# A change to a kernel

A Trainium2 kernel in raw Bass. Each change is traced through the code before it is run; then its result is given, and at the end why.

## The inputs

From the reference program:

~~~python
kernel_name = 'mk_xattn_ffn_d1_seqx_r4_1186a9'
~~~

The reference program's inputs, by name, type and shape:

~~~text
x: float32 [8, 256, 256]
ctx_1024: float32 [8, 77, 256]
mask_BxSxS2_ik1: int32 [8, 256, 77]
L0_xattn_gamma: float32 [256]
L0_xattn_beta: float32 [256]
L0_ffn_w_gate: float32 [256, 8]
L0_ffn_w_gate_up: float32 [8, 256, 2048]
L0_ffn_w_down: float32 [8, 1024, 256]
~~~

## The kernel

This version passes the check below. Parts that the changes do not touch are left out, as marked.

~~~python
from contextlib import ExitStack
import concourse.bass as bass
from concourse import mybir
F32 = mybir.dt.float32
F32R = mybir.dt.float32r
BF16 = mybir.dt.bfloat16
F16 = mybir.dt.float16
I32 = mybir.dt.int32
ALU = mybir.AluOpType
ACT = mybir.ActivationFunctionType
X = mybir.AxisListType.X
P = 128
OFF = -1e36
LOWEST = -3e38
TINY = 1.2e-38
EPS = 1e-5
def block_count(tokens, experts):
    return (2 * tokens - experts) // P + experts
def build(nc, x, ctx, mask, gamma, beta, w_gate, w_gate_up, w_down, out):
    B, S, D = x.shape
    T = ctx.shape[1]
    E, _, F2 = w_gate_up.shape
    F = F2 // 2
    KD = D // P
    TOK = B * S
    NT = TOK // P
    TPB = S // P
    NBLK = block_count(TOK, E)
    HALF = F // 2
    CH = HALF // P
    TE = T + E
    PIECE = 4 * D
    PIECES = (KD * F2 + F // P * D) // PIECE
    GU = KD * F2 // PIECE
    RAW = 3
    ROW = D + E
    BY_ACT = NT - 1
    MASKED = -2.0 ** 119
    ROUND = 1.5 * 2.0 ** 30
    QUOTA = 2
    PAIRS = B // 2
    FULL = TOK // P
    REGION = FULL * P
    VAL = D + 1 + E
    EPS_COL = 16.0 * EPS ** 0.5
    COLS = NBLK + FULL + 1
    GROUPS = [range(0, 4), range(4, 8), range(8, NT - 2), range(NT - 2, NT)]
# ... lines 48 to 53 left out
    rows_d = nc.dram_tensor("rows_d", (TOK + 1 + P, ROW), F32).ap()
    rows_t = rows_d[1:TOK + 1, :].rearrange("(b p j) d -> p b (j d)", b=B, j=TPB)
    with ExitStack() as stack:
        def sb(name, shape, dt=F32):
            return stack.enter_context(nc.sbuf_tensor(name, shape, dt))
        def sem(name):
            return stack.enter_context(nc.semaphore(name))
        ident = sb("ident", [P, P])
        before = sb("before", [P, P], BF16)
# ... lines 63 to 164 left out
        def place_sel(t):
            return (place_early if t < NT // 2 else place_late)[:, 2 * t % NT:2 * t % NT + 2, :]
        ban = sb("ban", [P, NT, T], BF16)
        bank = [stack.enter_context(nc.psum_tensor(f"bank{i}", [P, 512], F32)) for i in range(8)]
# ... lines 169 to 184 left out
        def over_e(ap, n):
            return ap.unsqueeze(2).to_broadcast([P, n, E])
        def over_t(ap, n):
            return ap.unsqueeze(1).to_broadcast([P, n, E])
        def tiles(b):
            return slice(TPB * b, TPB * (b + 1))
        def span(g):
            return slice(g[0], g[-1] + 1)
# ... lines 193 to 295 left out
        def arrival(b, s):
            return 8 * (b - s) + 16
        def later(b, n):
            return not isinstance(b, int) or b >= n
        def split_high(eng, c):
            eng.wait_ge(raw_in, 16 * (c + 1))
            eng.activation(w2[:, bass.ds(c % (2 * PIECES), 1), :, 0, :].rearrange("p a g d -> p (a g) d"),
                           raw[:, bass.ds(c % RAW, 1)].rearrange("p a g d -> p (a g) d"), ACT.Copy).then_inc(w_hi, 1)
        def split_low(eng, c):
            eng.wait_ge(w_hi, c + 1)
            piece = w2[:, bass.ds(c % (2 * PIECES), 1)]
            eng.tensor_tensor(piece[:, :, :, 1, :].rearrange("p a g d -> p (a g) d"),
                              raw[:, bass.ds(c % RAW, 1)].rearrange("p a g d -> p (a g) d"),
                              piece[:, :, :, 0, :].rearrange("p a g d -> p (a g) d").bitcast(F32),
                              ALU.subtract).then_inc(w_lo, 1)
        def pieces_due(eng, b):
            lo = eng.value_load(split_t[0:1, bass.ds(b, 1)], min_val=PIECES, max_val=PIECES * E)
            hi = eng.value_load(split_t[0:1, bass.ds(b + 1, 1)], min_val=PIECES, max_val=PIECES * E)
            return lo, hi
        def split_due(eng, pieces, split):
            lo, hi = pieces
            with eng.If(lo < hi):
                with eng.Fori(lo, hi) as c:
                    split(eng, c)
# ... lines 320 to 322 left out
            def load_x(b):
                sp.dma_start(x_sb[:, tiles(b), 0:D], x_t[:, b]).then_inc(x_in[b], 16)
# ... lines 325 to 358 left out
            sp.dma_start(out[TOK:TOK + P, :], empty[:, 0:D]).then_inc(spare_out, 16)
            for b in range(B):
                if b < B - 1:
                    sp.wait_ge(x1_set, b + 1)
                else:
                    sp.wait_ge(x1_last, 1)
                if b == B - 1:
                    sp.wait_ge(z_last, TPB)
                sp.dma_start(rows_t[:, b, :], x_sb[:, tiles(b), :].rearrange("p j d -> p (j d)")).then_inc(rows_out, 16)
                sp.dma_start(out_t[:, b], x_sb[:, tiles(b), 0:D]).then_inc(x1_out, 16)
                if 4 <= b < 4 + PIECES - RAW:
                    load_piece(0, RAW + b - 4)
            with sp.Fori(1, E) as e:
                for i in range(PIECES):
                    load_piece(e, i)
        @block.gpsimd
        def _(pool):
            pool.memset(ident[:], 0.0).then_inc(zeroed, 1)
            pool.memset(before[:], 0.0).then_inc(zeroed, 1)
            pool.memset(ident_b[:], 0.0).then_inc(zeroed, 1)
            pool.memset(up_to[:], 1.0).then_inc(zeroed, 1)
            pool.memset(least[:], 0.0).then_inc(zeroed, 1)
            pool.memset(ones[:], 1.0).then_inc(const, 1)
            pool.memset(ones_f[:], 1.0).then_inc(const, 1)
            pool.memset(neg_half[:], -0.5).then_inc(const, 1)
            pool.wait_ge(zeroed, 5)
            pool.affine_select(out=ident[:], in_=ident[:], compare_op=ALU.not_equal, fill=1.0, base=0,
                               pattern=[[-1, P]], channel_multiplier=1).then_inc(const, 1)
            def x_rstd(i):
                pool.wait_ge(var1, i + 1)
                pool.tensor_tensor(rstd[:, 4 * i:4 * (i + 1)], var_eps[:, 4 * i:4 * (i + 1)], neg_half[:, 0:4],
                                   ALU.pow).then_inc(rstd1, 1)
            def scales(b):
                pool.wait_ge(squared, TPB * (b + 1))
                pool.tensor_tensor(att_scale[:, tiles(b)], att_var[:, tiles(b)], neg_half[:, 0:TPB], ALU.pow).then_inc(att_scale_set, 1)
            def x1(b):
                pool.wait_ge(scaled_set, TPB * (b + 1))
                pool.wait_ge(x_gate_set, b + 1)
                pool.tensor_tensor(x_sb[:, tiles(b), :], scaled[:, b % 2], x_sb[:, tiles(b), :], ALU.add).then_inc(x1_set, 1)
            pool.affine_select(out=ident_b[:], in_=ident_b[:], compare_op=ALU.not_equal, fill=1.0, base=0,
                               pattern=[[-1, P]], channel_multiplier=1).then_inc(const, 1)
            pool.affine_select(out=before[:], in_=before[:], compare_op=ALU.is_ge, fill=1.0, base=0,
                               pattern=[[-1, P]], channel_multiplier=1).then_inc(const, 1)
            pool.memset(vals[:, :, 0:1], EPS_COL).then_inc(eps_col_set, 1)
            pool.affine_select(out=up_to[:], in_=up_to[:], compare_op=ALU.is_ge, fill=0.0, base=0,
                               pattern=[[1, E], [-1, E]], channel_multiplier=0).then_inc(const, 1)
            pool.affine_select(out=least[:], in_=least[:], compare_op=ALU.is_ge, fill=TINY, base=-1,
                               pattern=[[1, E], [-1, E]], channel_multiplier=0).then_inc(const, 1)
            pool.iota(neg_count[:], pattern=[[-1, P]], base=0, channel_multiplier=0,
                      allow_small_or_imprecise_dtypes=True).then_inc(const, 1)
            pool.iota(count_hi[:], pattern=[[P, P]], base=int(ROUND), channel_multiplier=0,
                      allow_small_or_imprecise_dtypes=True).then_inc(const, 1)
            pool.memset(begin[:], 0.0).then_inc(begin_set, 1)
            pool.wait_ge(begin_set, 1)
            pool.iota(begin[:, 0:NT * E].rearrange("p (n e) -> p n e", e=E), pattern=[[0, NT], [REGION // P, E]], base=0,
                      channel_multiplier=0, allow_small_or_imprecise_dtypes=True).then_inc(begin_set, 1)
            pool.iota(number[:].rearrange("p (b j) -> p b j", j=TPB), pattern=[[S, B], [1, TPB]], base=1, channel_multiplier=TPB,
                      allow_small_or_imprecise_dtypes=True).then_inc(const, 1)
            pool.iota(neg_number[:].rearrange("p (b j) -> p b j", j=TPB), pattern=[[-S, B], [-1, TPB]], base=-1,
                      channel_multiplier=-TPB, allow_small_or_imprecise_dtypes=True).then_inc(const, 1)
            pool.memset(gamma_b[:, D:ROW], 1.0).then_inc(const, 1)
            pool.iota(spare_no[:], pattern=[[0, 1]], base=TOK + 1, channel_multiplier=1,
                      allow_small_or_imprecise_dtypes=True).then_inc(const, 1)
            pool.iota(warm_i[:], pattern=[[0, 1]], base=0, channel_multiplier=1).then_inc(warm_i_set, 1)
            pool.iota(block_start[:], pattern=[[P, NBLK]], base=0, channel_multiplier=0,
                      allow_small_or_imprecise_dtypes=True).then_inc(const, 1)
            pool.memset(packed[:], 0.0).then_inc(packed_zero, 1)
            pool.memset(empty[:], 0.0).then_inc(empty_set, 1)
            pool.wait_ge(const, 15)
            pool.wait_ge(centred_set, 1)
            pool.tensor_copy(ctxT[:, :, :, T:TE], wg_sb[:, :, 0, :].unsqueeze(1).to_broadcast([P, B, KD, E])).then_inc(ctxw_set, 1)
            x_rstd(0)
            x_rstd(1)
            scales(0)
            x_rstd(2)
            x1(0)
            scales(1)
            x_rstd(3)
            for b in range(2, B):
                x1(b - 1)
                scales(b)
            def gather(b, at):
                if b >= 2:
                    pool.wait_ge(tokT_ps, b - 1)
                    pool.wait_ge(lead_set, b - 1)
                pool.indirect_dma_start(
                    out=tok[:, b % 2, :], out_offset=None,
                    in_=rows_d, in_offset=bass.IndirectOffsetOnAxis(ap=at, axis=0)).then_inc(tok_in[b % 2], 16)
            def add_beta(b):
                pool.wait_ge(beta_in, 16)
                pool.wait_ge(tok_in[b % 2], arrival(b, b % 2))
                pool.tensor_tensor(tok[:, b % 2, 0:D], tok[:, b % 2, 0:D], beta_b[:], ALU.add).then_inc(tok_beta, 1)
            def row_scale(b):
                pool.wait_ge(row_var_set, b + 1)
                s = b % 2
                pool.tensor_tensor(row_rstd[:, s:s + 1], row_var[:, s:s + 1], neg_half[:, 0:1], ALU.pow).then_inc(row_rstd_set, 1)
            def add(b):
                pool.wait_ge(y_set, b + 1)
                if b > 0:
                    pool.wait_ge(added, 16 * b)
                pool.indirect_dma_start(
                    out=out, out_offset=bass.IndirectOffsetOnAxis(ap=out_i[:, b:b + 1], axis=0),
                    in_=y_sb[:, b % 2, :], in_offset=None, compute_op=ALU.add).then_inc(added, 16)
            pool.wait_ge(rows_spare, 32)
            pool.wait_ge(warm_i_set, 1)
            pool.indirect_dma_start(
                out=warm_row[:], out_offset=None,
                in_=w_gate, in_offset=bass.IndirectOffsetOnAxis(ap=warm_i[:, 0:1], axis=0)).then_inc(warm_in, 16)
            pool.wait_ge(rows_out, 16 * B)
            pool.wait_ge(gather_0_set, 1)
            gather(0, gather_0[:, 0:1])
            row_scale(0)
            pool.wait_ge(gather_set, 1)
            gather(1, gather_i[:, 1:2])
            pool.wait_ge(tok_beta, 1)
            add_beta(1)
            row_scale(1)
            gather(2, gather_i[:, 2:3])
            add_beta(2)
            row_scale(2)
            pool.wait_ge(warm_in, 16)
            pool.wait_ge(out_set, 1)
            pool.wait_ge(x1_out, 16 * B)
            pool.wait_ge(spare_out, 16)
            for b in range(1, NBLK):
                if b + 2 < NBLK:
                    gather(b + 2, gather_i[:, b + 2:b + 3])
                    add_beta(b + 2)
                add(b - 1)
                if b + 2 < NBLK:
                    row_scale(b + 2)
            add(NBLK - 1)
            pool.wait_ge(added, 16 * NBLK)
        @block.vector
        def _(dve):
            done = {route: 0, tables: 0, index: 0}
            def after(chain):
                dve.wait_ge(chain, done[chain])
            def step(chain, ins):
                ins.then_inc(chain, 1)
                done[chain] += 1
            def ctx_means(i, b0, b1):
                dve.wait_ge(ctx_in[min(i, 1)], 16)
                dve.tensor_reduce(ctx_sum[:, b0:b1], vals[:, b0:b1, 1:D + 1], X, ALU.add).then_inc(ctx_sum_set, 1)
                dve.wait_ge(ctx_sum_set, i + 1)
                dve.tensor_scalar(ctx_mean[:, b0:b1], ctx_sum[:, b0:b1], -1.0 / D, None, ALU.mult).then_inc(ctx_mean_set, 1)
            def bans(i, b0, b1):
                dve.wait_ge(mask_in[i], 16)
                part = slice(TPB * b0, TPB * b1)
                dve.tensor_scalar(ban[:, part, :], cap[:, part, :].bitcast(I32), 0.0, MASKED, ALU.is_equal, ALU.mult).then_inc(ban_set, 1)
            def x_stats(i):
                four = slice(4 * i, 4 * (i + 1))
                for t in range(4 * i, 4 * (i + 1)):
                    if t % TPB == 0:
                        dve.wait_ge(x_in[t // TPB], 16)
                    dve.bn_stats(stats[:, t, :], x_sb[:, t, 0:D]).then_inc(stats1, 1)
                for t in range(4 * i, 4 * (i + 1)):
                    dve.wait_ge(stats1, t + 1)
                    dve.bn_aggr(mv[:, t, :], stats[:, t, :]).then_inc(mv1, 1)
                dve.wait_ge(mv1, 4 * (i + 1))
                dve.tensor_scalar(var_eps[:, four], mv[:, four, 1], EPS, None, ALU.add).then_inc(var1, 1)
            def masked_logits(b):
                dve.wait_ge(logit_ps, b + 1)
                dve.tensor_reduce(most[:, tiles(b)], ps_logit[b % 2][:, :, 0:T], X, ALU.max).then_inc(most_set, 1)
                dve.wait_ge(bias_set, 1)
                dve.tensor_tensor(x_gate[:, tiles(b), :], ps_logit[b % 2][:, :, T:TE], over_t(bias_g[:], TPB),
                                  ALU.add).then_inc(x_gate_set, 1)
                dve.wait_ge(most_set, b + 1)
                dve.wait_ge(rstd1, b // 2 + 1)
                dve.scalar_tensor_tensor(out=neg_max[:, tiles(b)], in0=most[:, tiles(b)], scalar=-1.0, in1=rstd[:, tiles(b)],
                                         op0=ALU.mult, op1=ALU.mult).then_inc(masked, 1)
            def last_gates():
                b = B - 1
                dve.wait_ge(att_scale_set, b + 1)
                dve.wait_ge(att_ps, TPB * (b + 1))
                dve.wait_ge(x_gate_set, b + 1)
                for t in range(TPB * b, TPB * (b + 1)):
                    dve.scalar_tensor_tensor(out=z[:, t, :], in0=ps_att[t % 3][:, D + 1:VAL], scalar=att_scale[:, t:t + 1],
                                             in1=x_gate[:, t, :], op0=ALU.mult, op1=ALU.add).then_inc(z_last, 1)
            def scaled_values(b, j):
                t = TPB * b + j
                dve.wait_ge(gamma_in, 16)
                dve.wait_ge(att_scale_set, b + 1)
                dve.wait_ge(att_ps, t + 1)
                if b >= 2:
                    dve.wait_ge(x1_set, b - 1)
                dve.scalar_tensor_tensor(out=scaled[:, b % 2, j, :], in0=ps_att[t % 3][:, 1:VAL], scalar=att_scale[:, t:t + 1],
                                         in1=gamma_b[:], op0=ALU.mult, op1=ALU.mult).then_inc(scaled_set, 1)
            def choose(g):
                n, part = len(g), span(g)
                zs = z[:, part, :]
                if g[-1] < NT - TPB:
                    dve.wait_ge(x1_set, g[-1] // TPB + 1)
                else:
                    dve.wait_ge(z_last, TPB)
                step(route, dve.tensor_tensor(versus[:, 0:n], zs.unsqueeze(2).to_broadcast([P, n, E, E]),
                                              zs.unsqueeze(3).to_broadcast([P, n, E, E]), ALU.subtract))
                after(route)
                step(route, dve.tensor_tensor(beaten[:, 0:n], versus[:, 0:n], least[:].unsqueeze(1).to_broadcast([P, n, E, E]),
                                              ALU.is_ge))
                after(route)
                step(route, dve.tensor_reduce(losses[:, part, :], beaten[:, 0:n], X, ALU.add))
                after(route)
                dve.tensor_scalar(chosen[:, part, :], losses[:, part, :], 1.5, None, ALU.is_lt).then_inc(chosen_set, 1)
            def slots(i, g):
                n, part = len(g), span(g)
                dve.wait_ge(chosen_set, i + 1)
                dve.wait_ge(rank_ps, i + 1)
                dve.tensor_tensor(slot_c[:, part, :], ps_rank[:, part, :], chosen[:, part, :], ALU.mult).then_inc(rank_read, 1)
                dve.wait_ge(rank_read, i + 1)
                step(route, dve.tensor_reduce(slot[:, part, 1], slot_c[:, part, :], X, ALU.max))
                step(route, dve.tensor_reduce(both[:, part], slot_c[:, part, :], X, ALU.add))
                after(route)
                step(route, dve.tensor_tensor(slot[:, part, 0], both[:, part], slot[:, part, 1], ALU.subtract))
                after(route)
                step(route, dve.tensor_scalar(hi[:, part, :], slot[:, part, :], 0.5 - P / 2, ROUND, ALU.add, ALU.add))
                after(route)
                dve.scalar_tensor_tensor(out=neg_lo[:, part, :], in0=hi[:, part, :], scalar=-ROUND, in1=slot[:, part, :],
                                         op0=ALU.add, op1=ALU.subtract).then_inc(parts_set, 1)
            def select(g):
                n, part = len(g), span(g)
                after(route)
                dve.tensor_tensor(token_sel[:, 2 * g[0]:2 * (g[-1] + 1), :].rearrange("p (n c) q -> p n c q", c=2),
                                  count_hi[:].unsqueeze(1).unsqueeze(1).to_broadcast([P, n, 2, P]),
                                  hi[:, part, :].unsqueeze(3).to_broadcast([P, n, 2, P]), ALU.is_equal).then_inc(token_set, 1)
            def last_places():
                dve.wait_ge(parts_set, len(GROUPS))
                for t in range(BY_ACT, NT):
                    for c in range(2):
                        dve.tensor_scalar(place_sel(t)[:, c, :], neg_count[:], neg_lo[:, t, c:c + 1], number[:, t:t + 1], ALU.is_equal, ALU.mult
                                          ).then_inc(last_place, 1)
            def row_stats(b, s, e):
                own = tok[:, s, bass.ds(D + e, 1)]
                if isinstance(b, int) and b == 0:
                    dve.wait_ge(tok_in[0], 16)
                    dve.wait_ge(beta_in, 16)
                    dve.tensor_tensor(tok[:, 0, 0:D], tok[:, 0, 0:D], beta_b[:], ALU.add).then_inc(tok_beta, 1)
                dve.wait_ge(tok_beta, b + 1)
                dve.bn_stats(row_stat[:, s, :], tok[:, s, 0:D]).then_inc(row_stats_set, 1)
                dve.max(top[:, s, :], tok[:, s, D:ROW]).then_inc(top_set, 1)
                dve.wait_ge(row_stats_set, b + 1)
                if not isinstance(b, int):
                    dve.sem_inc(row_seen, 1)
                dve.bn_aggr(row_mv[:, s, :], row_stat[:, s, :]).then_inc(row_mv_set, 1)
                dve.wait_ge(top_set, b + 1)
                dve.tensor_scalar(other[:, s:s + 1], own, top[:, s, 0:1], top[:, s, 1:2], ALU.subtract, ALU.subtract).then_inc(other_set, 1)
                dve.wait_ge(row_mv_set, b + 1)
                dve.tensor_scalar(tok[:, s, 0:D], tok[:, s, 0:D], row_mv[:, s, 0:1], None, ALU.subtract).then_inc(tok_set, 1)
                if later(b, 2):
                    dve.wait_ge(row_rstd_set, b - 1)
                dve.tensor_scalar(row_var[:, s:s + 1], row_mv[:, s, 1:2], EPS, None, ALU.add).then_inc(row_var_set, 1)
                dve.wait_ge(other_set, b + 1)
                dve.tensor_scalar(lead[:, s:s + 1], own, other[:, s:s + 1], 0.5, ALU.add, ALU.mult).then_inc(lead_set, 1)
            ends_row = ends[0:1, 0:E - 1].unsqueeze(1).to_broadcast([1, NBLK, E - 1])
            def block_experts():
                after(tables)
                start_row = block_start[:].unsqueeze(2).to_broadcast([1, NBLK, E - 1])
                step(tables, dve.tensor_tensor(past[:], start_row, ends_row, ALU.is_ge))
                after(tables)
                step(tables, dve.tensor_reduce(expert_f[:], past[:], X, ALU.add))
                after(tables)
                step(tables, dve.tensor_copy(expert_t[:], expert_f[:]))
            ctx_means(0, 0, 2)
            dve.wait_ge(colsum_ps, 1)
            dve.scalar_tensor_tensor(out=wg_sb[:, :, 0, :], in0=ps_colsum.unsqueeze(1).to_broadcast([P, KD, E]), scalar=-1.0 / D,
                                     in1=w_gate_sb[:], op0=ALU.mult, op1=ALU.add).then_inc(centred_set, 1)
            dve.wait_ge(centred_set, 1)
            dve.wait_ge(cols_in, 32 * KD)
            dve.scalar_tensor_tensor(out=wg_sb[:, :, 1, :], in0=wg_sb[:, :, 0, :], scalar=16.0,
                                     in1=gamma_c[:].unsqueeze(2).to_broadcast([P, KD, E]), op0=ALU.mult, op1=ALU.mult).then_inc(wg_set, 1)
            dve.tensor_tensor(wg_sb[:, :, 2, :], wg_sb[:, :, 0, :], beta_c[:].unsqueeze(2).to_broadcast([P, KD, E]),
                              ALU.mult).then_inc(wg_set, 1)
            ctx_means(1, 2, 4)
            bans(0, 0, 2)
            x_stats(0)
            dve.wait_ge(bias_ps, 1)
            dve.tensor_copy(bias_g[:], ps_bias).then_inc(bias_set, 1)
            masked_logits(0)
            ctx_means(2, 4, B)
            bans(1, 2, B)
            for i in range(B + 1):
                if i >= 2:
                    scaled_values(i - 2, 0)
                    scaled_values(i - 2, 1)
                if i + 1 < B:
                    masked_logits(i + 1)
                if i < 3:
                    x_stats(i + 1)
                if 3 <= i < 6:
                    split_low(dve, i - 3)
                if i == 5:
                    choose(GROUPS[0])
                if i == 6:
                    choose(GROUPS[1])
                if i == 7:
                    slots(0, GROUPS[0])
                    select(GROUPS[0])
            slots(1, GROUPS[1])
            select(GROUPS[1])
            choose(GROUPS[2])
            last_gates()
            scaled_values(B - 1, 0)
            scaled_values(B - 1, 1)
            slots(2, GROUPS[2])
            choose(GROUPS[3])
            dve.wait_ge(scaled_set, NT)
            dve.tensor_tensor(x_sb[:, tiles(B - 1), 0:D], scaled[:, (B - 1) % 2, :, 0:D], x_sb[:, tiles(B - 1), 0:D], ALU.add).then_inc(x1_last, 1)
            select(GROUPS[2])
            slots(3, GROUPS[3])
            select(GROUPS[3])
            last_places()
            step(tables, dve.tensor_scalar(count_up[:], ps_count, float(P - 1), None, ALU.add))
            after(tables)
            step(tables, dve.tensor_scalar(blocks_i[:], count_up[:], P.bit_length() - 1, None, ALU.arith_shift_right))
            dve.wait_ge(token_ps, len(GROUPS))
            step(index, dve.tensor_scalar(spare_0[:], ps_token[:, 0:1], 0.0, spare_no[:], ALU.is_equal, ALU.mult))
            after(index)
            dve.tensor_tensor(gather_0[:], ps_token[:, 0:1], spare_0[:], ALU.add).then_inc(gather_0_set, 1)
            after(tables)
            step(tables, dve.tensor_scalar(padded[:], blocks_i[:], float(P), float(P), ALU.mult, ALU.max))
            after(tables)
            step(tables, dve.tensor_tensor(cum_part[:], up_to[:], padded[:].unsqueeze(1).to_broadcast([P, E, E]), ALU.mult))
            after(tables)
            step(tables, dve.tensor_reduce(ends[:], cum_part[:], X, ALU.add))
            after(tables)
            step(tables, dve.tensor_tensor(start_f[:], ends[:], padded[:], ALU.subtract))
            after(tables)
            dve.tensor_scalar(start_i[:], start_f[:], 1.0 / P, None, ALU.mult).then_inc(start_set, 1)
            block_experts()
            split_low(dve, 3)
            row_stats(0, 0, 0)
            def tok_low(b, s):
                dve.wait_ge(tokT_hi_set, b + 1)
                dve.tensor_tensor(tokT_lo[:, s], ps_tokT.rearrange("p (k c) -> p k c", k=KD), tokT_hi[:, s].bitcast(F32),
                                  ALU.subtract).then_inc(tokT_lo_set, 1)
            def gate_half(b, s, h):
                dve.wait_ge(gated_set, 2 * b + h + 1)
                if later(b, 1):
                    dve.wait_ge(aT_ps, 2 * b + h - 1)
                dve.scalar_tensor_tensor(out=act[:, h, :], in0=ps_u[h][:, :], scalar=row_rstd[:, s:s + 1], in1=gated[:, h, :],
                                         op0=ALU.mult, op1=ALU.mult).then_inc(act_set, 1)
            def act_low(b, h):
                dve.wait_ge(aT_hi_set, 2 * b + h + 1)
                dve.tensor_tensor(aT_lo[:, h], ps_aT[h][:, :].rearrange("p (k c) -> p k c", k=CH), aT_hi[:, h].bitcast(F32),
                                  ALU.subtract).then_inc(aT_lo_set, 1)
            def weighted(b, s):
                dve.wait_ge(share_beta_set, b + 1)
                dve.wait_ge(down_done, 2 * b + 2)
                if later(b, 1):
                    dve.wait_ge(y_set, b)
                dve.scalar_tensor_tensor(out=y_low[:], in0=ps_y[:, D:2 * D], scalar=share_at[:, s:s + 1], in1=share_beta[:, s, :],
                                         op0=ALU.mult, op1=ALU.add).then_inc(y_low_set, 1)
                if later(b, 2):
                    dve.wait_ge(added, 16 * (b - 1))
                dve.wait_ge(y_low_set, b + 1)
                dve.scalar_tensor_tensor(out=y_sb[:, s, :], in0=ps_y[:, 0:D], scalar=share_at[:, s:s + 1],
                                         in1=y_low[:], op0=ALU.mult, op1=ALU.add).then_inc(y_set, 1)
            def expert_of(b):
                return dve.value_load(expert_t[0:1, bass.ds(b, 1)], min_val=0, max_val=E - 1)
            def experts(b, s, last=False, ahead=True):
                gate_half(b, s, 0)
                act_low(b - 1, 1)
                if not last:
                    tok_low(b + 1, 1 - s)
                    pieces = pieces_due(dve, b)
                gate_half(b, s, 1)
# ... lines 725 to 756 left out
            step(tables, dve.tensor_tensor(due[:, 0, :], due[:, 0, :], due[:, 1, :], ALU.add))
            after(tables)
            step(tables, dve.tensor_tensor(due[:, 0, 0:NBLK - 1], due[:, 0, 0:NBLK - 1], due[:, 3, 1:NBLK], ALU.max))
            after(tables)
            step(tables, dve.tensor_tensor(split_t[:, 1:NBLK + 1], due[:, 0, :], due[:, 2, :], ALU.min))
            after(tables)
            dve.memset(split_t[:, 0:1], PIECES).then_inc(tables_set, 1)
            gate_half(0, 0, 0)
            row_stats(1, 1, expert_of(1))
            tok_low(1, 1)
            gate_half(0, 0, 1)
            act_low(0, 0)
            split_low(dve, PIECES - 1)
            row_stats(2, 0, expert_of(2))
            split_due(dve, pieces_due(dve, 0), split_low)
            experts(1, 1)
            experts(2, 0)
            with dve.Fori(1, NBLK // 2 - 1) as i:
                experts(2 * i + 1, 1)
                experts(2 * i + 2, 0)
            experts(NBLK - 2, 1, ahead=False)
            experts(NBLK - 1, 0, last=True, ahead=False)
            act_low(NBLK - 1, 1)
            weighted(NBLK - 1, 0)
        @block.scalar
        def _(act_e):
            act_e.dma_start(vals[:, 0:2, 1:D + 1], ctx_t[:, 0:2, :]).then_inc(ctx_in[0], 16)
            act_e.dma_start(vals[:, 2:B, 1:D + 1], ctx_t[:, 2:B, :]).then_inc(ctx_in[1], 16)
            act_e.dma_start(cap[:, 0:4, :].rearrange("p (b j) t -> p b (j t)", j=TPB).bitcast(I32), mask_t[:, 0:2, :]).then_inc(mask_in[0], 16)
            def centre(b):
                act_e.wait_ge(ctx_mean_set, min(b // 2, 2) + 1)
                act_e.activation(vals[:, b, 1:D + 1], vals[:, b, 1:D + 1], ACT.Identity, bias=ctx_mean[:, b:b + 1]).then_inc(vals_set, 1)
            def copy_ctxT(g):
                act_e.wait_ge(ctxT_ps, g + 1)
                act_e.activation(ctxT[:, 2 * g:2 * g + 2, :, 0:T], ps_ctxT, ACT.Copy, scale=1.0 / 16).then_inc(ctxT_set, 1)
            def copy_ctxg(g):
                act_e.wait_ge(ctxg_ps, g + 1)
                act_e.activation(vals[:, 2 * g:2 * g + 2, D + 1:VAL], ps_ctxg, ACT.Copy).then_inc(ctxg_set, 1)
            def copy_xT(b):
                act_e.wait_ge(xT_ps, b + 1)
                if b >= 2:
                    act_e.wait_ge(logit_ps, b - 1)
                act_e.activation(xT[:, b % 2], ps_xT[b % 2], ACT.Copy).then_inc(xT_set, 1)
            def exps(b):
                act_e.wait_ge(masked, b + 1)
                act_e.wait_ge(x_gate_set, b + 1)
                for j in range(TPB):
                    t = TPB * b + j
                    act_e.activation(probs[:, b % 2, j, :], ps_logit[b % 2][:, j, 0:T], ACT.Exp, bias=neg_max[:, t:t + 1],
                                     scale=rstd[:, t:t + 1]).then_inc(probs_set, 1)
            def copy_pT(b):
                act_e.wait_ge(pT_ps, b + 1)
                if b >= 2:
                    act_e.wait_ge(att_ps, TPB * (b - 1))
                act_e.activation(probsT[:, b % 2], ps_pT[b % 2], ACT.Copy).then_inc(pT_set, 1)
            def square(t):
                act_e.wait_ge(att_ps, t + 1)
                if t >= 2:
                    act_e.wait_ge(squared, t - 1)
                act_e.activation(tok[:, t % 2, 0:D + 1], ps_att[t % 3][:, 0:D + 1], ACT.Square, scale=1.0 / 16,
                                 accum_out=att_var[:, t:t + 1]).then_inc(squared, 1)
            act_e.dma_start(cap[:, 4:NT, :].rearrange("p (b j) t -> p b (j t)", j=TPB).bitcast(I32), mask_t[:, 2:B, :]).then_inc(mask_in[1], 16)
            act_e.dma_start(gamma_b[:, 0:D], gamma.partition_broadcast(P)).then_inc(gamma_in, 16)
            centre(0)
            centre(1)
            copy_xT(0)
            copy_ctxT(0)
            copy_ctxg(0)
            centre(2)
            centre(3)
            copy_xT(1)
            for i in range(B + 1):
                g = i // 2 + 1
                if i >= 1:
                    copy_pT(i - 1)
                if i < B:
                    exps(i)
                if i + 2 < B:
                    copy_xT(i + 2)
                if g < PAIRS:
                    if i % 2 == 0:
                        copy_ctxT(g)
                    else:
                        copy_ctxg(g)
                if 1 <= i < 3:
                    centre(2 * i + 2)
                    centre(2 * i + 3)
                if i >= 1:
                    square(TPB * (i - 1))
                    square(TPB * (i - 1) + 1)
                if 2 <= i < 5:
                    split_high(act_e, i - 2)
            def places(i, g):
                act_e.wait_ge(parts_set, i + 1)
                for t in g:
                    for c in range(2):
                        act_e.activation(place_sel(t)[:, c, :], neg_count[:], ACT.Abs, bias=neg_lo[:, t, c:c + 1], scale=-1.0
                                         ).then_inc(apart_set, 1)
                for t in g:
                    part = place_sel(t)
                    act_e.wait_ge(apart_set, 2 * (t + 1))
                    act_e.activation(part, part, ACT.Relu, bias=number[:, t:t + 1], scale=neg_number[:, t:t + 1]).then_inc(place_set, 1)
            places(0, GROUPS[0])
            places(1, GROUPS[1])
            places(2, GROUPS[2])
            places(3, range(GROUPS[3][0], BY_ACT))
            for c in range(3, PIECES):
                split_high(act_e, c)
            act_e.activation(silu_ready[:], neg_half[:, 0:1], ACT.Silu)
            act_e.wait_ge(packed_zero, 1)
            act_e.wait_ge(gather_0_set, 1)
            act_e.activation(packed[:, 0:FULL], ps_token[:, 0:FULL], ACT.Copy).then_inc(packed_set, 1)
            act_e.wait_ge(start_set, 1)
            firsts = [act_e.value_load(start_i[0:1, e:e + 1], min_val=1, max_val=NBLK - 1) for e in range(1, E)]
            def pack(e):
                act_e.wait_ge(packed_set, e)
                act_e.activation(packed[:, bass.ds(firsts[e - 1], FULL)], ps_token[:, e * FULL:(e + 1) * FULL], ACT.Copy).then_inc(packed_set, 1)
            def tok_high(b, s):
                act_e.wait_ge(tokT_ps, b + 1)
                act_e.activation(tokT_hi[:, s], ps_tokT.rearrange("p (k c) -> p k c", k=KD), ACT.Copy).then_inc(tokT_hi_set, 1)
            def silu(b, s, h):
                act_e.wait_ge(gu_ps, 2 * b + h + 1)
                act_e.wait_ge(row_rstd_set, b + 1)
                if later(b, 1):
                    act_e.wait_ge(act_set, 2 * b + h - 1)
                act_e.activation(gated[:, h, :], ps_g[h][:, :], ACT.Silu, scale=row_rstd[:, s:s + 1]).then_inc(gated_set, 1)
            def act_high(b, h):
                act_e.wait_ge(aT_ps, 2 * b + h + 1)
                if later(b, 1):
                    act_e.wait_ge(down_done, 2 * b + h - 1)
                act_e.activation(aT_hi[:, h], ps_aT[h][:, :].rearrange("p (k c) -> p k c", k=CH), ACT.Copy).then_inc(aT_hi_set, 1)
            def weigh(b, s):
                act_e.wait_ge(lead_set, b + 1)
                if later(b, 2):
                    act_e.wait_ge(y_set, b - 1)
                act_e.activation(odds[:, s:s + 1], lead[:, s:s + 1], ACT.Tanh, scale=row_rstd[:, s:s + 1]).then_inc(odds_set, 1)
                act_e.wait_ge(odds_set, b + 1)
                act_e.activation(share_at[:, s:s + 1], odds[:, s:s + 1], ACT.Copy, bias=0.5, scale=0.5).then_inc(share_set, 1)
                act_e.wait_ge(share_set, b + 1)
                act_e.activation(share_beta[:, s, :], beta_b[:], ACT.Copy, scale=share_at[:, s:s + 1]).then_inc(share_beta_set, 1)
            def experts(b, s, last=False):
                silu(b, s, 0)
                act_high(b - 1, 1)
                weigh(b, s)
                if not last:
                    tok_high(b + 1, 1 - s)
                    pieces = pieces_due(act_e, b)
                silu(b, s, 1)
                act_high(b, 0)
                if not last:
                    split_due(act_e, pieces, split_high)
            tok_high(0, 0)
            for e in range(1, E):
                pack(e)
            silu(0, 0, 0)
            weigh(0, 0)
            tok_high(1, 1)
            silu(0, 0, 1)
            act_high(0, 0)
            act_e.wait_ge(tables_set, 1)
            split_due(act_e, pieces_due(act_e, 0), split_high)
# ... lines 918 to 926 left out
        def _(pe):
            def spin(n, to):
                for _ in range(n):
                    pe.matmul(to[:, :].rearrange("p (a c) -> p a c", a=4), ones[:], ones[:].unsqueeze(1).to_broadcast([P, 4, P]),
                              start=True, stop=True)
            def turn_ctx(g):
                pe.wait_ge(vals_set, 2 * (g + 1))
                if g > 0:
                    pe.wait_ge(ctxg_set, g)
                    spin(1, bank[7])
                for b in range(2):
                    for k in range(KD):
                        ins = pe.transpose(ps_ctxT[:, b, k, :], vals[:, 2 * g + b, 1 + k * P:1 + (k + 1) * P], ident[0:T, 0:T])
                ins.then_inc(ctxT_ps, 1)
            def gate_ctx(g):
                pe.wait_ge(ctxT_set, g + 1)
                pe.wait_ge(wg_set, 2)
                for b in range(2):
                    for k in range(KD):
                        ins = pe.matmul(ps_ctxg[:, b, :], ctxT[:, 2 * g + b, k, 0:T], wg_sb[:, k, 1, :], start=(k == 0), stop=(k == KD - 1))
                ins.then_inc(ctxg_ps, 1)
            def turn_x(b):
                pe.wait_ge(x_in[b], 16)
                if b >= 2:
                    pe.wait_ge(xT_set, b - 1)
                    spin(1, bank[b % 2])
                for j in range(TPB):
                    for k in range(KD):
                        ins = pe.transpose(ps_xT[b % 2][:, KD * j + k, :], x_sb[:, TPB * b + j, k * P:(k + 1) * P], ident[:])
                ins.then_inc(xT_ps, 1)
            def logits(b):
                pe.wait_ge(xT_set, b + 1)
                pe.wait_ge(ctxT_set, b // 2 + 1)
                pe.wait_ge(ctxw_set, 1)
                pe.wait_ge(ban_set, min(b // 2, 1) + 1)
                if b >= 2:
                    pe.wait_ge(pT_set, b - 1)
                    spin(1, bank[2 + b % 2])
                for j in range(TPB):
                    for k in range(KD):
                        pe.matmul(ps_logit[b % 2][:, j, :], xT[:, b % 2, KD * j + k, :], ctxT[:, b, k, :],
                                  start=(k == 0), stop=False, skip_group_check=True)
                    ins = pe.matmul(ps_logit[b % 2][:, j, 0:T], ident_b[:], ban[:, TPB * b + j, :], start=False, stop=True,
                                    skip_group_check=True)
                ins.then_inc(logit_ps, 1)
            def turn_probs(b):
                pe.wait_ge(probs_set, TPB * (b + 1))
                for j in range(TPB):
                    ins = pe.transpose(ps_pT[b % 2][:, j, :], probs[:, b % 2, j, :], ident[:])
                ins.then_inc(pT_ps, 1)
            def values(b):
                pe.wait_ge(pT_set, b + 1)
                pe.wait_ge(ctxg_set, b // 2 + 1)
                pe.wait_ge(eps_col_set, 1)
                pe.wait_ge(bias_set, 1)
                for j in range(TPB):
                    t = TPB * b + j
                    if t >= 3:
                        pe.wait_ge(scaled_set, t - 2)
                        pe.wait_ge(squared, t - 2)
                    spin(1, bank[4 + t % 3])
                    pe.matmul(ps_att[t % 3], probsT[:, b % 2, j, :], vals[:, b, :], start=True, stop=True).then_inc(att_ps, 1)
            def ranks(i, g):
                if i == 0:
                    pe.wait_ge(begin_set, 2)
                    pe.wait_ge(ctxg_set, PAIRS)
                    pe.matmul(bank[7][:, 0:(NT + 1) * E], ones_f[:], begin[:], start=True, stop=True, skip_group_check=True)
                else:
                    pe.wait_ge(rank_read, i)
                pe.wait_ge(chosen_set, i + 1)
                for t in g:
                    pe.matmul(ps_rank[:, t, :], before[:], chosen[:, t, :], start=False, stop=True, skip_group_check=True)
                    ins = pe.matmul(ps_rank[:, t + 1:NT + 1, :], ones[:], chosen[:, t, :].unsqueeze(1).to_broadcast([P, NT - t, E]),
                                    start=False, stop=True, skip_group_check=True)
                ins.then_inc(rank_ps, 1)
            def tokens(i, g):
                pe.wait_ge(token_set, i + 1)
                for t in g:
                    if t < BY_ACT:
                        pe.wait_ge(place_set, t + 1)
                    else:
                        pe.wait_ge(last_place, 2 * (t - BY_ACT + 1))
                    for c in range(2):
                        ins = pe.matmul(ps_token, place_sel(t)[:, c, :], token_sel[:, 2 * t + c, :], start=(t == 0 and c == 0), stop=True,
                                        skip_group_check=True)
                ins.then_inc(token_ps, 1)
            pe.wait_ge(const, 5)
            spin(12, bank[0])
            pe.wait_ge(wg_in, 16)
            for k in range(KD):
                ins = pe.matmul(ps_colsum, ones_f[:], w_gate_sb[:, k, :], start=(k == 0), stop=(k == KD - 1))
            ins.then_inc(colsum_ps, 1)
            turn_x(0)
            turn_ctx(0)
            pe.wait_ge(wg_set, 2)
            for k in range(KD):
                ins = pe.matmul(ps_bias, ones_f[:], wg_sb[:, k, 2, :], start=(k == 0), stop=(k == KD - 1))
            ins.then_inc(bias_ps, 1)
            turn_x(1)
            gate_ctx(0)
            logits(0)
            for i in range(B + 1):
                g = i // 2 + 1
                if i + 2 < B:
                    turn_x(i + 2)
                if i >= 1:
                    values(i - 1)
                if g < PAIRS and i % 2 == 0:
                    turn_ctx(g)
                if i + 1 < B:
                    logits(i + 1)
                if g < PAIRS and i % 2 == 1:
                    gate_ctx(g)
                if i < B:
                    turn_probs(i)
                if i == 6:
                    ranks(0, GROUPS[0])
                if i == 7:
                    ranks(1, GROUPS[1])
            pe.wait_ge(token_set, 1)
            spin(3, bank[1])
            pe.wait_ge(token_set, 2)
            spin(3, bank[1])
            ranks(2, GROUPS[2])
            pe.wait_ge(z_last, TPB)
            spin(3, bank[1])
            pe.wait_ge(scaled_set, NT)
            spin(3, bank[1])
            tokens(0, GROUPS[0])
            tokens(1, GROUPS[1])
            pe.wait_ge(rank_read, 3)
            spin(4, bank[1])
            ranks(3, GROUPS[3])
            spin(4, bank[1])
            tokens(2, GROUPS[2])
            spin(2, bank[1])
            tokens(3, GROUPS[3])
            spin(4, bank[1])
            pe.wait_ge(gather_0_set, 1)
            spin(4, bank[1])
            pe.wait_ge(start_set, 1)
            spin(6, bank[1])
            pe.wait_ge(w_lo, 4)
            spin(3, bank[1])
            pe.wait_ge(tok_in[0], 16)
            spin(2, bank[1])
            pe.wait_ge(row_stats_set, 1)
            spin(2, bank[1])
            def turn_tok(b, s):
                pe.wait_ge(tok_set, b + 1)
                if later(b, 1):
                    pe.wait_ge(tokT_lo_set, b)
                for k in range(KD):
                    ins = pe.transpose(ps_tokT[:, k * P:(k + 1) * P], tok[:, s, k * P:(k + 1) * P], ident[:])
                ins.then_inc(tokT_ps, 1)
            def gate_up(b, s, h, place):
                if h == 0:
                    pe.wait_ge(tokT_lo_set, b + 1)
                if later(b, 1):
                    pe.wait_ge(act_set, 2 * b + h - 1)
                for k in range(KD):
                    if not later(b, 1) and h == 0:
                        pe.wait_ge(w_lo, (k + 1) * (GU // KD))
                    for tokens_, part in ((tokT_hi, 0), (tokT_hi, 1), (tokT_lo, 0)):
                        for half, ps in ((0, ps_g[h]), (1, ps_u[h])):
                            w = w2[:, bass.ds(place + k * (GU // KD) + half, 1), 2 * h:2 * h + 2, part, :]
                            ins = pe.matmul(ps[:, :], tokens_[:, s, k, :], w.rearrange("p a g d -> p (a g) d"),
                                            start=(k == 0 and tokens_ is tokT_hi and part == 0),
                                            stop=(k == KD - 1 and tokens_ is tokT_lo))
                ins.then_inc(gu_ps, 1)
            def turn_act(b, h):
                pe.wait_ge(act_set, 2 * b + h + 1)
                if later(b, 1):
                    pe.wait_ge(aT_lo_set, 2 * b + h - 1)
                for c in range(CH):
                    ins = pe.transpose(ps_aT[h][:, c * P:(c + 1) * P], act[:, h, c * P:(c + 1) * P], ident[:])
                ins.then_inc(aT_ps, 1)
            def down(b, h, place):
                pe.wait_ge(aT_lo_set, 2 * b + h + 1)
                if h == 0 and later(b, 1):
                    pe.wait_ge(y_set, b)
                for c in range(CH):
                    w = w2[:, bass.ds(place + GU + h, 1), c, :, :]
                    pe.matmul(ps_y[:, :], aT_hi[:, h, c, :], w.rearrange("p a t d -> p (a t d)"),
                              start=(h == 0 and c == 0), stop=False, skip_group_check=True)
                    ins = pe.matmul(ps_y[:, 0:D], aT_lo[:, h, c, :], w[:, :, 0, :].rearrange("p a d -> p (a d)"),
                                    start=False, stop=(h == 1 and c == CH - 1), skip_group_check=True)
                ins.then_inc(down_done, 1)
            def place_of(b):
                return pe.value_load(place_t[0:1, bass.ds(b, 1)], min_val=0, max_val=PIECES)
            def weights_there(b):
                pe.wait_ge(w_lo, pe.value_load(weights_t[0:1, bass.ds(b, 1)], min_val=PIECES, max_val=PIECES * E))
# ... lines 1119 to 1154 left out
_INS = ["x", "ctx_1024", "mask_BxSxS2_ik1", "L0_xattn_gamma", "L0_xattn_beta", "L0_ffn_w_gate", "L0_ffn_w_gate_up",
        "L0_ffn_w_down"]
def kernel(**inputs):
# ... lines 1158 to 1162 left out
    for name in _INS:
        a = np.ascontiguousarray(inputs[name])
        arrays[f"in_{name}"] = a
        args.append(nc.dram_tensor(f"in_{name}", a.shape, mybir.dt.from_np(a.dtype), kind="ExternalInput").ap())
    B, S, D = inputs["x"].shape
    out = nc.dram_tensor("out", (B * S + P, D), F32, kind="ExternalOutput").ap()
# ... lines 1169 to 1172 left out
~~~

## The check

Each version is built for the chip and then run in the instruction-level simulator with its race detector on. The run must end, and the outputs must be finite and agree with the reference within bounds. A version can fail by a data race, a semaphore race, a deadlock, NaN or inf, wrong values, a read of memory that it has not written, or a refusal by the build. The simulator fills memory that was never written with NaN and refuses most reads of bytes that still belong to an earlier tile.

## Change 1, to the kernel above

~~~diff
--- before.py
+++ after.py
@@ -427,14 +427,10 @@
             pool.wait_ge(const, 15)
             pool.wait_ge(centred_set, 1)
             pool.tensor_copy(ctxT[:, :, :, T:TE], wg_sb[:, :, 0, :].unsqueeze(1).to_broadcast([P, B, KD, E])).then_inc(ctxw_set, 1)
-            x_rstd(0)
-            x_rstd(1)
+            for i in range(B // 2):
+                x_rstd(i)
             scales(0)
-            x_rstd(2)
-            x1(0)
-            scales(1)
-            x_rstd(3)
-            for b in range(2, B):
+            for b in range(1, B):
                 x1(b - 1)
                 scales(b)
             def gather(b, at):
@@ -636,21 +632,21 @@
             masked_logits(0)
             ctx_means(2, 4, B)
             bans(1, 2, B)
-            for i in range(B + 1):
-                if i >= 2:
-                    scaled_values(i - 2, 0)
-                    scaled_values(i - 2, 1)
+            for i in range(B + 2):
                 if i + 1 < B:
                     masked_logits(i + 1)
+                if i >= 3:
+                    scaled_values(i - 3, 0)
+                    scaled_values(i - 3, 1)
                 if i < 3:
                     x_stats(i + 1)
                 if 3 <= i < 6:
                     split_low(dve, i - 3)
-                if i == 5:
+                if i == 6:
                     choose(GROUPS[0])
-                if i == 6:
+                if i == 7:
                     choose(GROUPS[1])
-                if i == 7:
+                if i == 8:
                     slots(0, GROUPS[0])
                     select(GROUPS[0])
             slots(1, GROUPS[1])
@@ -825,14 +821,17 @@
             centre(2)
             centre(3)
             copy_xT(1)
-            for i in range(B + 1):
+            for i in range(B + 2):
                 g = i // 2 + 1
-                if i >= 1:
+                if 1 <= i <= B:
                     copy_pT(i - 1)
                 if i < B:
                     exps(i)
                 if i + 2 < B:
                     copy_xT(i + 2)
+                if i >= 2:
+                    square(TPB * (i - 2))
+                    square(TPB * (i - 2) + 1)
                 if g < PAIRS:
                     if i % 2 == 0:
                         copy_ctxT(g)
@@ -841,9 +840,6 @@
                 if 1 <= i < 3:
                     centre(2 * i + 2)
                     centre(2 * i + 3)
-                if i >= 1:
-                    square(TPB * (i - 1))
-                    square(TPB * (i - 1) + 1)
                 if 2 <= i < 5:
                     split_high(act_e, i - 2)
             def places(i, g):
@@ -1025,12 +1021,12 @@
             turn_x(1)
             gate_ctx(0)
             logits(0)
-            for i in range(B + 1):
+            for i in range(B + 2):
                 g = i // 2 + 1
                 if i + 2 < B:
                     turn_x(i + 2)
-                if i >= 1:
-                    values(i - 1)
+                if i >= 2:
+                    values(i - 2)
                 if g < PAIRS and i % 2 == 0:
                     turn_ctx(g)
                 if i + 1 < B:
@@ -1039,9 +1035,9 @@
                     gate_ctx(g)
                 if i < B:
                     turn_probs(i)
-                if i == 6:
+                if i == 7:
                     ranks(0, GROUPS[0])
-                if i == 7:
+                if i == 8:
                     ranks(1, GROUPS[1])
             pe.wait_ge(token_set, 1)
             spin(3, bank[1])
~~~

### Trace

1. The diff, in order.
 - Pool: `x_rstd(0..3)` all come before `scales(0)`, then `x1(b-1)`, `scales(b)` for b = 1..B-1. It touches `rstd`, `att_scale`, `x_sb`, `var1`, `rstd1`, `squared`, `scaled_set` and `x1_set`.
 - DVE: the loop grows to B+2 trips. `masked_logits(i+1)` now comes before `scaled_values(i-3, ·)`, which was `scaled_values(i-2, ·)` and came first. `choose` and `slots` move one trip later. It touches `ps_logit`, `ps_att` and `scaled_set`.
 - ACT: the loop grows to B+2 trips, `copy_pT` is guarded by `1 <= i <= B`, and `square` moves to batch i-2, ahead of `copy_ctxT`/`copy_ctxg` and `centre`. It touches `tok`, `att_var`, `squared` and `ps_att`.
 - PE: the loop grows to B+2 trips, `values(i-2)` replaces `values(i-1)`, and the two `ranks` calls move one trip later. It touches banks 4 to 6, `att_ps` and `rank_ps`.

2. Sizes. `GROUPS` ends with `range(NT - 2, NT)`. Four `x_stats` calls of four tiles cover NT = 16, and the original pool calls ran `x_rstd(0)` to `x_rstd(3)`. `turn_x` packs TPB·KD blocks of 128 columns into one bank. This fits B = 8, TPB = 2, NT = 16. `range(B // 2)` gives 0..3, the same four calls as before.

3. Pool hunk. Does `x_rstd(3)` before `scales(0)` block anything? It waits `var1` >= 4, met by `x_stats(3)` on DVE trip 2. Before that, DVE needs `masked_logits(1)` to `masked_logits(3)`, with `rstd1` >= 1, 2, 2. Those come from `x_rstd(0)` and `x_rstd(1)`, whose `var1` 1 and 2 come from `x_stats(0)` before the loop and `x_stats(1)` on trip 0. `masked_logits(2)` on trip 1 needs `rstd1` >= 2, and that is available. Nothing on DVE up to trip 2 needs `att_scale`, so no cycle arises from this hunk.

4. PE trips 0 to 2. Before the loop, `logits(0)` makes `logit_ps` = 1.
 - Trip 0: `turn_x(2)`, `turn_ctx(1)`, `logits(1)` (`logit_ps` = 2), `turn_probs(0)`.
 - Trip 1: `turn_x(3)`, `logits(2)` (waits `pT_set` >= 1, gives 3), `gate_ctx(1)`, `turn_probs(1)`.
 - Trip 2: `turn_x(4)`, `values(0)`, `turn_ctx(2)`, `logits(3)` (waits `pT_set` >= 2, gives 4), `turn_probs(2)`.
 In `values(0)` t = 0 and 1, so `if t >= 3` is false. It waits `pT_set` >= 1, `ctxg_set` >= 1, `eps_col_set` and `bias_set`, which all come from earlier work. `att_ps` becomes 2.

5. ACT trips 0 to 2. Trip 1 does `copy_pT(0)`, `exps(1)`, `copy_xT(3)`, `copy_ctxg(1)`, `centre(4)`, `centre(5)`. Trip 2 does `copy_pT(1)`, `exps(2)`, `copy_xT(4)`, `square(0)`, `square(1)`, then `copy_ctxT(2)`. Could `square(1)` ahead of `copy_ctxT(2)` stall PE? It waits `att_ps` >= 2, which `values(0)` gives before `turn_ctx(2)` on PE trip 2. `logits(3)` needs `ctxT_set` >= 2, set on trip 0. That order closes.

6. `probsT` with the later `values`: `copy_pT(b)` writes slot b % 2 and keeps `act_e.wait_ge(att_ps, TPB * (b - 1))`. For b = 2 that is `att_ps` >= 2, so `values(0)` has completed. The slot is guarded by a completion count, and no overwrite is possible while it is being read.

7. PE trip 3. `turn_x(5)` waits `xT_set` >= 4, and `copy_xT(3)` gave it on ACT trip 1. Then comes `values(1)`, with t = 2 and 3. Tile 2 takes bank 6 without a scaled wait, and `att_ps` becomes 3. Tile 3 takes bank 4 again and meets `pe.wait_ge(scaled_set, t - 2)`, that is `scaled_set` >= 1, and `squared` >= 1. The second is met by `square(0)`. Only after this does PE reach `logits(4)`, which would make `logit_ps` = 5.

8. Who raises `scaled_set`? Only `scaled_values`, through `.then_inc(scaled_set, 1)`. In the new DVE loop its first call is at i = 3, as `scaled_values(0, 0)`, and before it on the same trip comes `masked_logits(4)`. That begins with `dve.wait_ge(logit_ps, b + 1)`, that is `logit_ps` >= 5. Trips 0 to 2 call `masked_logits(1)`, `(2)`, `(3)` and no `scaled_values`, so `scaled_set` is 0 when DVE stops there.

9. Is there another route to `logit_ps` = 5? The only increment is at the end of `logits(b)` on PE, once per call. Five calls need `logits(4)`, which PE issues behind the unmet wait inside `values(1)`. The PE sequence is one stream, and the reorder window that the Trainium skill's TensorE page describes pulls only weight loads ahead. It does not carry a later matmul past a blocked one. So PE waits for DVE's `scaled_values(0, 0)` and DVE waits for PE's `logits(4)`.

10. Does the earlier order tell the same story? There trip i ran `scaled_values(i-2)` before `masked_logits(i+1)`, while PE's `values(i-1)` with t = 2i-1 needed `scaled_set` >= 2i-3. `scaled_values(i-2, 0)` supplies exactly that count, before DVE's wait on `logits(i+1)`. In the new code PE trip i needs `scaled_set` >= 2i-5, supplied by `scaled_values(i-3, 0)`, now placed behind the wait. The shift by one batch is consistent, and it is the swap within the trip that closes the cycle.

11. The other engines at that moment. ACT trip 3 finishes `copy_pT(2)`, `exps(3)`, `copy_xT(5)` and `square(2)` (`att_ps` >= 3), then stops in `square(3)` on `att_ps` >= 4. Pool passes `scales(0)` and stops in `x1(0)` on `scaled_set` >= 2. Neither can raise `scaled_set` or `logit_ps`.

12. Earlier faults of another kind? Bank 4 is first used for attention in `values(0)`, behind `bias_set`. `tok` as square scratch keeps its `squared` waits for t >= 2. The later `choose`, `slots` and `ranks` shifts are never reached. The left-out lines hold set-up and buffers, while both engines' relevant loops are printed.

13. Weighing. The cycle of steps 7 to 9 is certain on every schedule and comes at trip 3 of the attention loop, with no race found before it. The forecast is a hang: PE on `scaled_set` >= 1, DVE on `logit_ps` >= 5.

Verdict before the run: it deadlocks (chance of passing: 2 in 100).

### Result

The version deadlocked.

~~~text
DeadlockException: Deadlock detected!
simulate(): machine quiescent with 7 timeline(s) still parked — deadlock:
  Core 0: PE waits for DVE, DVE waits for PE.
  The program has branches, so an instruction said to be still to come may never run.
  Core 0: PE is stuck at I-2981 (EventSemaphore, just before kernel.py:926): scaled_set (Sem157) is 0 and must be >= 1. DVE I-1003 (TensorScalarPtr, kernel.py:541) would add 1, but comes 5 instructions after I-994, where DVE is stuck; 15 more instructions would add to it.
  Core 0: DVE is stuck at I-994 (TensorReduce, kernel.py:518): logit_ps (Sem147) is 4 and must be >= 5. PE I-2995 (Matmult, kernel.py:965) would add 1, but comes 11 instructions after I-2981, where PE is stuck; 3 more instructions would add to it.
  Core 0: ACT is stuck at I-2047 (EventSemaphore, just before kernel.py:812): att_ps (Sem153) is 3 and must be >= 4. PE I-2983 (Matmult, kernel.py:984) would add 1, but comes 2 instructions after I-2981, where PE is stuck; 12 more instructions would add to it.
  Core 0: SP is stuck at I-76 (DMACopy, kernel.py:367): x1_set (Sem158) is 0 and must be >= 1. PL I-251 (TensorTensor, kernel.py:397) would add 1, but comes 1 instruction after I-250, where PL is stuck; 6 more instructions would add to it.
  Core 0: PL is stuck at I-250 (EventSemaphore, just before kernel.py:397): scaled_set (Sem157) is 0 and must be >= 2. DVE I-1003 (TensorScalarPtr, kernel.py:541) would add 1, but comes 5 instructions after I-994, where DVE is stuck; 15 more instructions would add to it.
~~~

## Trying a fix

Steps 7 to 10 found this fault: PE holds `logits(4)` behind `scaled_set` >= 1 (0 now), DVE holds `scaled_values(0, 0)` behind `logit_ps` >= 5 (4 now). The repair must issue `scaled_values(i - 3, ·)` before `masked_logits(i + 1)`, leaving the one-batch shift intact.

~~~diff
--- before.py
+++ after.py
@@ -634,9 +634,9 @@
             bans(1, 2, B)
             for i in range(B + 2):
-                if i + 1 < B:
-                    masked_logits(i + 1)
                 if i >= 3:
                     scaled_values(i - 3, 0)
                     scaled_values(i - 3, 1)
+                if i + 1 < B:
+                    masked_logits(i + 1)
                 if i < 3:
                     x_stats(i + 1)
~~~

On DVE trip i, `scaled_values(i - 3, ·)` needs only `values(i - 3)` from PE trip i - 1, so it frees `values(i - 2)` and then `logits(i + 1)`. The later `choose`, `slots` and `ranks` calls also find their counts: `ranks(0)` on PE trip 7 follows `choose` on DVE trip 6. The remaining risk is a left-out buffer overlap, since `split_low` and `split_high` now follow an earlier batch's reads. A pass is likely. Chance of passing: 90 in 100.

The patched version passed the check.

The run confirms that the DVE order within a trip was the fault; the patched version was not run on a chip. The patch cures it and gives up only `masked_logits` ahead of `scaled_values`. Issuing `logits(i + 1)` before `values(i - 2)` on PE would also break this cycle, untested, so "must" in the try was too strong. "Needs only `values(i - 3)`" is false: `dve.wait_ge(att_scale_set, b + 1)` also needs Pool's `scales`. The later calls were not tested alone.

## Why change 1 failed

The deciding rule comes from the code: each engine issues in order, so a wait can be met only if the source of its count is not issued behind a wait that depends on it. Before the change, each trip with both calls issued `scaled_values` ahead of `masked_logits`, so the attention bank was released before DVE waited for the next logits. A chip would hang too (not run).

The trace in hindsight. The forecast was right, and by the reported cause. Steps 7 to 9 decided it. Step 10 isolated the swap within the trip, and the patched version, which undoes only that swap, bears it out. Step 11's side waits also match the message. Step 12 is wrong that the left-out lines hold only set-up and buffers: lines 725 to 756, for one, begin inside DVE's `experts`. They come after this loop, so the forecast does not turn on them. The doubts about Pool's earlier `x_rstd(3)`, `square` ahead of `copy_ctxT`, and the later `ranks`, `choose` and `slots` are settled for the simulator by the pass, which keeps them all.

To carry over. When a software pipeline's stages are moved to another trip or swapped within one, write down the count each wait needs, the instructions that can raise it, and the waits issued ahead of them on their engines. If the count cannot be reached without passing a wait that leads back to the first one, through two engines or more, the order deadlocks. Look at the first trip where each rotating buffer is reused, here for `ps_att[t % 3]` at tile 3.
